# A change to a kernel

A Trainium2 kernel in Tile. Each change is traced through the code before it is run; then its result is given, and at the end why.

## The inputs

From the reference program:

~~~python
kernel_name = 'mk_decoder_preln_d1_seqx_r4_360aa9'
~~~

The reference program's inputs, by name, type and shape:

~~~text
x: float32 [8, 112, 512]
ctx_2048: float32 [8, 375, 512]
L0_attn_Wqkv_w: float32 [1536, 512]
L0_attn_Wqkv_b: float32 [1536]
L0_xattn_ln_w: float32 [512]
L0_xattn_ln_b: float32 [512]
L0_xattn_wq: float32 [2048, 512]
L0_xattn_wq_scale: float32 []
L0_xattn_q_in_scale: float32 [512]
L0_xattn_wqx: float32 [2048, 512]
L0_xattn_wqx_scale: float32 []
L0_xattn_qx_in_scale: float32 [512]
L0_xattn_wk: float32 [1024, 512]
L0_xattn_wk_scale: float32 []
L0_xattn_k_in_scale: float32 [512]
L0_xattn_wv: float32 [1024, 512]
L0_xattn_wv_scale: float32 []
L0_xattn_v_in_scale: float32 [512]
L0_xattn_w_kv_x: float32 [2048, 512]
L0_xattn_qln_w: float32 [128]
L0_xattn_qln_b: float32 [128]
L0_xattn_kln_w: float32 [128]
L0_xattn_kln_b: float32 [128]
L0_xattn_qxln_w: float32 [128]
L0_xattn_qxln_b: float32 [128]
L0_xattn_kxln_w: float32 [128]
L0_xattn_kxln_b: float32 [128]
L0_xattn_wproj: float32 [512, 4096]
L0_xattn_proj_w_scale: float32 []
L0_xattn_proj_in_scale: float32 []
L0_xattn_proj_smooth: float32 [4096]
L0_ffn_w_gate_up: float32 [4096, 512]
L0_ffn_w_proj: float32 [512, 2048]
~~~

## The kernel

This version passes the check below. Parts that the changes do not touch are left out, as marked.

~~~python
from contextlib import ExitStack
import ml_dtypes
import numpy as np
import concourse.bass as bass
import concourse.tile as tile
from concourse import mybir
# ... lines 7 to 12 stand in the diff
ALU = mybir.AluOpType
AX = mybir.AxisListType
P = 128
B, S, H = 8, 112, 512
HB = B // 2
SH = HB * S
KC = H // P
SC, NJ, CJ = 375, 3, 125
LN_EPS = 1e-5
# ... lines 22 to 27 stand in the diff
def decoder_layer(
    ctx: ExitStack,
    tc: tile.TileContext,
    x: bass.AP,
    ctxT: bass.AP,
    vecs: bass.AP,
    vbias: bass.AP,
    rope: bass.AP,
    wqkv: bass.AP,
    wattn: bass.AP,
    wgu: bass.AP,
    wdown: bass.AP,
    out: bass.AP,
):
# ... lines 42 to 62 stand in the diff
        xs.append(t)
    for b in range(HB):
        nc.sync.dma_start(out=xs[b], in_=x[b])
    vec = const.tile([P, NV], F32, tag="vec", name="vec")
    nc.sync.dma_start(out=vec, in_=vecs)
    w_qk = [load_w(wqkv[0]), load_w(wqkv[1])]
    tab = const.tile([P, 4, S], F32, tag="tab", name="tab")
    nc.sync.dma_start(out=tab, in_=rope)
    for b in range(HB, B):
        nc.sync.dma_start(out=xs[b], in_=x[b])
    w_v = load_w(wqkv[2])
    vb = const.tile([S, H], F32, tag="vb", name="vb")
    nc.sync.dma_start(out=vb, in_=vbias.partition_broadcast(S))
    ident = const.tile([P, P], F32, tag="ident", name="ident")
    make_identity(nc, ident)
    mask = const.tile([S, S], F32, tag="mask", name="mask")
    make_causal_mask(nc, mask, -10000.0)
    expo = const.tile([P, 16], F32, tag="expo", name="expo")
    nc.gpsimd.memset(expo, -0.5)
    ones1 = const.tile([P, 1], F32, tag="ones1", name="ones1")
# ... lines 83 to 107 stand in the diff
        mv = sm(2)
# ... lines 109 to 148 stand in the diff
        a2 = st.enter_context(tc.tile_pool(name="a2", bufs=2))
        hT = a1.tile([P, KC, B * S], F32, tag="hT", name="hT")
        for half in range(2):
            hs = []
            for i in range(HB):
# ... lines 154 to 167 stand in the diff
                )
            qb = a2.tile([P, HB, S], F32, tag="qb", name=uid("qb"))
            nc.scalar.activation(
                qb.rearrange("p b s -> p (b s)"), pq[:, :SH], AF.Identity, bias=col(V_QKB + oc)
            )
            sw = a2.tile([P, HB, S], F32, tag="sw", name=uid("sw"))
# ... lines 174 to 176 left out
            t = 2 * (oc // 4)
            c = tab[:, t : t + 1, :].to_broadcast([P, HB, S])
            s = tab[:, t + 1 : t + 2, :].to_broadcast([P, HB, S])
            d = a1.tile([P, HB, S], F32, tag=f"qk{half}_{oc}", name=f"qk{half}_{oc}")
            nc.gpsimd.tensor_tensor(qb, qb, c, ALU.mult)
            nc.vector.tensor_tensor(sw, sw, s, ALU.mult)
            nc.gpsimd.tensor_tensor(d, qb, sw, ALU.add)
            qk[half, oc] = d
        def scores(b):
            half, i = divmod(b, HB)
            pv = ps()
            for k in range(KC):
# ... lines 189 to 195 stand in the diff
            v = a2.tile([S, 16, 33], F32, tag="v", name=uid("v"))
            nc.gpsimd.memset(v[:, :, 32:33], 1.0)
            nc.vector.tensor_tensor(
                v[:, :, 0:32],
                pv[:S, :].rearrange("p (h d) -> p h d", d=32),
                vb.rearrange("p (h d) -> p h d", d=32),
                ALU.add,
            )
            banks = [ps() for _ in range(4)]
            for oc in range(4):
                for r in range(4):
                    rows = slice(32 * r, 32 * r + 32)
                    nc.tensor.matmul(
                        banks[r][:S, oc * S : (oc + 1) * S],
                        lhsT=qk[half, oc][rows, i, :],
                        rhs=qk[half, 4 + oc][rows, i, :],
# ... lines 212 to 215 left out
            for r in range(4):
                p = a2.tile([S, 4, S], F32, tag="p", name=uid("p"), bufs=6)
                nc.vector.tensor_tensor(
                    p,
                    banks[r][:S, :SH].rearrange("p (h t) -> p h t", t=S),
                    mask.rearrange("p (o t) -> p o t", o=1).to_broadcast([S, 4, S]),
                    ALU.add,
                )
                nm = sm(4)
                nc.vector.tensor_reduce(nm[:S], p, AX.X, ALU.max, negate=True)
                nc.gpsimd.tensor_tensor(
                    p, p, nm[:S].rearrange("p (h o) -> p h o", o=1).to_broadcast([S, 4, S]), ALU.add
                )
                nc.scalar.activation(p, p, AF.Exp)
                ps_.append(p)
            return v, ps_
        def turned(b, v, ps_):
            pts = []
            for r in range(4):
                tp = ps()
                for oc in range(4):
                    nc.tensor.transpose(
                        tp[:S, oc * S : (oc + 1) * S], ps_[r][:, oc, :], ident[:S, :S]
                    )
                pt = a2.tile([S, 4, S], F32, tag="pt", name=uid("pt"), bufs=4)
                src = tp[:S, :SH].rearrange("p (h t) -> p h t", t=S)
                if r % 2:
                    nc.vector.tensor_copy(pt, src)
                else:
                    nc.scalar.copy(pt, src)
                pts.append(pt)
            return v, pts
        def attended(b, v, pts):
            for g in range(2):
                po = ps()
                for j in range(8):
                    h = 8 * g + j
                    nc.tensor.matmul(
                        po[:S, 33 * j : 33 * j + 33],
# ... lines 255 to 259 left out
                po3 = po[:S, : 8 * 33].rearrange("p (h d) -> p h d", d=33)
                ri = sm(8)
                ri3 = ri[:S].rearrange("p (h o) -> p h o", o=1)
                nc.vector.reciprocal(ri3, po3[:, :, 32:33])
                o = a2.tile([S, 8, 32], F32, tag="o", name=uid("o"))
                nc.vector.tensor_tensor(
                    o, po3[:, :, 0:32], ri3.to_broadcast([S, 8, 32]), ALU.mult
                )
                xg = xs[b][:, g * 256 : (g + 1) * 256]
                nc.gpsimd.tensor_tensor(xg, xg, o.rearrange("p h d -> p (h d)"), ALU.add)
# ... lines 270 to 278 stand in the diff
                attended(b - 1, *pts)
# ... lines 280 to 321 stand in the diff
                nc.tensor.transpose(
# ... lines 323 to 421 stand in the diff
                        pp[:S, j * S : (j + 1) * S],
                        lhsT=qT[:, j * S : (j + 1) * S],
                        rhs=kT[:, (j // 2) * S : (j // 2 + 1) * S],
# ... lines 425 to 452 stand in the diff
                        po[:, g * 2 * S : (g + 1) * 2 * S],
                        lhsT=v[:, g * P : (g + 1) * P],
                        rhs=pT[:, g * 2 * S : (g + 1) * 2 * S],
                        start=True,
# ... lines 457 to 497 stand in the diff
                    for j in range(NJ):
                        nc.tensor.transpose(
                            tp[:, j * CJ : (j + 1) * CJ],
# ... lines 501 to 513 stand in the diff
                        pp[:S, :SC],
                        lhsT=qT[:, j * S : (j + 1) * S],
                        rhs=kT[:, j // 2, :],
# ... lines 517 to 535 stand in the diff
                    for h in range(4):
                        nc.tensor.transpose(
                            tp[:CJ, h * S : (h + 1) * S],
                            p[:, h, j * CJ : (j + 1) * CJ],
                            ident[:S, :S],
# ... lines 541 to 547 stand in the diff
                        nc.tensor.matmul(
                            po[:, g * 2 * S : (g + 1) * 2 * S],
                            lhsT=vx[:, j, g * P : (g + 1) * P],
                            rhs=pT[:, j, g * 2 * S : (g + 1) * 2 * S],
                            start=(j == 0),
# ... lines 553 to 620 stand in the diff
        for blk in range(2):
            for half in range(2):
                cols = slice(half * SH, (half + 1) * SH)
                pair = []
# ... lines 625 to 643 stand in the diff
                    s2_ = f2.tile([P, SH], F32, tag="s2", name=uid("s2"))
                    nc.scalar.activation(s2_, d, AF.Square)
                    nc.gpsimd.tensor_tensor(sq[:, cols], sq[:, cols], s2_, ALU.add)
        if u % 2:
            if u + 1 < NU:
                wg = weights("gu", u + 1)
            last = u == NU - 1
            if last:
                pr = ps()
                for b in range(B):
# ... lines 654 to 656 left out
                        rhs=ones1,
                        start=True,
                        stop=True,
                    )
                rstd = rsqrt(pr[:S, 0:B], B, S, RMS_EPS, 1.0 / FF)
# ... lines 662 to 674 stand in the diff
                    nc.vector.tensor_tensor(ys[b], ys[b], po[:S, :], ALU.add)
                if last:
                    nc.vector.scalar_tensor_tensor(
                        ys[b], ys[b], rstd[:S, b : b + 1], xs[b], ALU.mult, ALU.add
                    )
                    nc.sync.dma_start(out=out[b], in_=ys[b])
def kernel(**inputs):
    import concourse.bacc as bacc
    from concourse.bass_utils import run_bass_kernel_spmd
    a = {k: np.asarray(v) for k, v in inputs.items()}
    def X(name):
# ... lines 686 to 688 left out
    def by_input(w):
        return w.reshape(-1, 512, KC, P).transpose(0, 3, 2, 1)
# ... lines 691 to 695 left out
    vecs = np.concatenate(
        [columns(qkvb[:1024]), columns(X("ln_w")), columns(X("ln_b"))]
        + [columns(X(n + "_in_scale")) for n in ("q", "k", "v", "qx")]
        + [columns(X(n)) for n in ("qln_w", "qln_b", "kln_w", "kln_b")]
        + [columns(X(n)) for n in ("qxln_w", "qxln_b", "kxln_w", "kxln_b")]
        + [columns(X("proj_smooth"))]
        + [
            np.broadcast_to(X(n).reshape(1, 1), (P, 1))
# ... lines 704 to 708 left out
    kv = by_input(beside(X("wk"), X("wv")))
    kvx = by_input(beside(X("w_kv_x")[:1024], X("w_kv_x")[1024:]))
    wattn = np.concatenate(
        [np.stack([wq, kv, wp[:4]], 1), np.stack([wqx, kvx, wp[4:]], 1)], 0
    )
    gu = a["L0_ffn_w_gate_up"]
# ... lines 715 to 743 left out
~~~

## The check

Each version is built for the chip and then run in the instruction-level simulator with its race detector on. The run must end, and the outputs must be finite and agree with the reference within bounds. A version can fail by a data race, a semaphore race, a deadlock, NaN or inf, wrong values, a read of memory that it has not written, or a refusal by the build. The simulator fills memory that was never written with NaN and refuses most reads of bytes that still belong to an earlier tile. Tile gives a tile its slot at its first write; tiles of one tag take their slots in the order in which the code first writes them, while other ready work may be reordered; a deadlock over slots is found when the kernel is built.

## Change 1, to the kernel above

~~~diff
--- before.py
+++ after.py
@@ -7,6 +7,7 @@
 from concourse._compat import with_exitstack
 from concourse.masks import make_causal_mask, make_identity
 F32 = mybir.dt.float32
+F32R = mybir.dt.float32r
 BF = mybir.dt.bfloat16
 U16 = mybir.dt.uint16
 AF = mybir.ActivationFunctionType
@@ -22,6 +23,7 @@
 RMS_EPS = float(2.0**-23)
 FF = 2048
 CLIP = float(np.float32(ml_dtypes.bfloat16(1e-8)))
+ISD = float(P) ** -0.5
 V_QKB, V_LNW, V_LNB, V_INS, V_HLN, V_SM, V_SC = 0, 8, 12, 16, 32, 40, 72
 NV = 78
 @with_exitstack
@@ -42,21 +44,29 @@
     nc = tc.nc
     const = ctx.enter_context(tc.tile_pool(name="const", bufs=1))
     xpool = ctx.enter_context(tc.tile_pool(name="x", bufs=1))
-    wpool = ctx.enter_context(tc.tile_pool(name="w", bufs=6))
+    wpool = ctx.enter_context(tc.tile_pool(name="w", bufs=12))
     small = ctx.enter_context(tc.tile_pool(name="small", bufs=6))
-    psum = ctx.enter_context(tc.tile_pool(name="psum", bufs=8, space=bass.MemoryType.PSUM))
+    banks8 = ctx.enter_context(ExitStack())
+    psum = banks8.enter_context(tc.tile_pool(name="psum", bufs=8, space=bass.MemoryType.PSUM))
+    attention = ctx.enter_context(ExitStack())
+    hlpool = attention.enter_context(tc.tile_pool(name="hl", bufs=32))
     count = [0]
     def uid(s):
         count[0] += 1
         return f"{s}_{count[0]}"
-    def ps():
-        return psum.tile([P, 512], F32, tag="ps", name=uid("ps"))
+    def ps(tag="ps", bufs=None):
+        return psum.tile([P, 512], F32, tag=tag, name=uid(tag), bufs=bufs)
+    def pa():
+        return ps("pa", 4)
     def sm(n, dt=F32):
         return small.tile([P, n], dt, tag=f"sm{n}", name=uid("sm"))
-    def load_w(src):
-        w = wpool.tile([P, KC, 512], F32, tag="w", name=uid("w"))
-        nc.sync.dma_start(out=w, in_=src)
-        return w
+    def load_w(src, pool=None, tag="w"):
+        ws = []
+        for k in range(KC):
+            w = (pool or wpool).tile([P, 512], F32, tag=tag, name=uid(tag))
+            nc.sync.dma_start(out=w, in_=src[:, k, :])
+            ws.append(w)
+        return ws
     xs = []
     for b in range(B):
         t = xpool.tile([S, H], F32, tag=f"x{b}", name=f"x{b}")
@@ -83,25 +93,44 @@
     nc.gpsimd.memset(ones1, 1.0)
     gones = const.tile([P, P], BF, tag="gones", name="gones")
     nc.gpsimd.memset(gones, 0.0)
-    nc.gpsimd.memset(gones[0:64, 0:64], 1.0)
-    nc.gpsimd.memset(gones[64:128, 64:128], 1.0)
+    nc.gpsimd.memset(gones[0:64, 0:64], 1.0 / 128.0)
+    nc.gpsimd.memset(gones[64:128, 64:128], 1.0 / 128.0)
     rins = const.tile([P, 16], F32, tag="rins", name="rins")
     nc.vector.reciprocal(rins, vec[:, V_INS : V_INS + 16])
     rsm = const.tile([P, 32], F32, tag="rsm", name="rsm")
     nc.vector.reciprocal(rsm, vec[:, V_SM : V_SM + 32])
+    nc.vector.tensor_scalar_mul(rsm[:, 0:16], rsm[:, 0:16], vec[:, V_SC + 2 : V_SC + 3])
     psc = const.tile([P, 1], F32, tag="psc", name="psc")
     nc.vector.tensor_mul(psc, vec[:, V_SC + 5 : V_SC + 6], vec[:, V_SC + 4 : V_SC + 5])
+    epsc = const.tile([P, 4], F32, tag="epsc", name="epsc")
+    nc.vector.tensor_mul(epsc, vec[:, V_SC : V_SC + 4], vec[:, V_SC : V_SC + 4])
+    nc.vector.reciprocal(epsc, epsc)
+    nc.vector.tensor_scalar_mul(epsc, epsc, LN_EPS)
+    sgn = const.tile([P, 4], F32, tag="sgn", name="sgn")
+    nc.vector.tensor_scalar(sgn, vec[:, V_SC : V_SC + 4], 0.0, 2.0, ALU.is_ge, ALU.mult)
+    nc.vector.tensor_scalar_add(sgn, sgn, -1.0)
+    hln = const.tile([P, 8], F32, tag="hln", name="hln")
+    for i, (sg, f) in enumerate(((0, ISD), (None, ISD), (1, 1.0), (None, 1.0), (3, ISD), (None, ISD), (None, 1.0), (None, 1.0))):
+        v = vec[:, V_HLN + i : V_HLN + i + 1]
+        if sg is None:
+            nc.vector.tensor_scalar_mul(hln[:, i : i + 1], v, f)
+        else:
+            nc.vector.tensor_scalar(hln[:, i : i + 1], v, sgn[:, sg : sg + 1], f, ALU.mult, ALU.mult)
     def col(i):
         return vec[:, i : i + 1]
+    def hcol(i):
+        return hln[:, i : i + 1]
+    def power(ve, n, rows):
+        r = sm(n)
+        nc.gpsimd.tensor_tensor(r[:rows], ve[:rows], expo[:rows, :n], ALU.pow)
+        return r
     def rsqrt(var, n, rows, eps, scale=None):
         ve = sm(n)
         if scale is None:
             nc.vector.tensor_scalar_add(ve[:rows], var, eps)
         else:
             nc.vector.tensor_scalar(ve[:rows], var, scale, eps, ALU.mult, ALU.add)
-        r = sm(n)
-        nc.gpsimd.tensor_tensor(r[:rows], ve[:rows], expo[:rows, :n], ALU.pow)
-        return r
+        return power(ve, n, rows)
     def layernorm(dst, src):
         st = sm(6)
         nc.vector.bn_stats(st[:S], src)
@@ -109,40 +138,68 @@
         nc.vector.bn_aggr(mv[:S], st[:S])
         r = rsqrt(mv[:S, 1:2], 1, S, LN_EPS)
         nc.vector.tensor_scalar(dst, src, mv[:S, 0:1], r[:S], ALU.subtract, ALU.mult)
-    def head_norms(parts):
+    def head_stats(parts, groups):
         rows, n = parts[0].shape[0], len(parts)
         mv = small.tile([P, n, 2], F32, tag=f"mv{n}", name=uid("mv"))
         for i, a in enumerate(parts):
             st = sm(6)
             nc.vector.bn_stats(st[:rows], a)
             nc.vector.bn_aggr(mv[:rows, i, :], st[:rows])
-        r = rsqrt(mv[:rows, :, 1], n, rows, LN_EPS)
-        for i, a in enumerate(parts):
-            nc.vector.tensor_scalar(
-                a, a, mv[:rows, i, 0:1], r[:rows, i : i + 1], ALU.subtract, ALU.mult
-            )
-    def fp8_round(pool, y, dst, n, last):
-        y16 = pool.tile([P, n], BF, tag="f8y", name=uid("y16"))
-        nc.vector.tensor_scalar(y16, y, 448.0, -448.0, ALU.min, ALU.max)
-        pw = pool.tile([P, n], U16, tag="f8p", name=uid("pw"))
-        nc.vector.tensor_single_scalar(pw, y16.bitcast(U16), 0x7F80, ALU.bitwise_and)
+        ve = sm(n)
+        at = 0
+        for m, eps in groups:
+            eps = eps if isinstance(eps, float) else eps[:rows]
+            nc.vector.tensor_scalar_add(ve[:rows, at : at + m], mv[:rows, at : at + m, 1], eps)
+            at += m
+        r = power(ve, n, rows)
+        nm = sm(n)
+        nc.vector.scalar_tensor_tensor(nm[:rows], mv[:rows, :, 0], -1.0, r[:rows], ALU.mult, ALU.mult)
+        return r, nm
+    def normalise(dst, src, r, nm, i):
+        rows = src.shape[0]
+        nc.scalar.activation(
+            dst, src, AF.Identity, bias=nm[:rows, i : i + 1], scale=r[:rows, i : i + 1]
+        )
+    def fp8_bounds(pool, y16, n):
+        nc.vector.tensor_scalar(y16, y16, 448.0, -448.0, ALU.min, ALU.max)
         big = pool.tile([P, n], BF, tag="f8m", name=uid("big"))
-        nc.vector.tensor_scalar(big, pw.bitcast(BF), 2.0**-6, 1.5 * 2.0**20, ALU.max, ALU.mult)
+        nc.vector.tensor_scalar(big, y16, 1.5 * 2.0**-6, 2.0**20, ALU.abs_max, ALU.mult)
+        return big
+    def fp8_round(pool, y16, dst, n, last):
+        big = fp8_bounds(pool, y16, n)
         t = pool.tile([P, n], F32, tag="f8t", name=uid("f8t"))
         nc.gpsimd.tensor_tensor(t, y16, big, ALU.add)
         last.tensor_tensor(dst, t, big, ALU.subtract)
-    def transposed_half(src, half, dst, w=None, b=None):
+    def transposed_half(src, half, sink):
         for k in range(KC):
             tp = ps()
             for i in range(HB):
                 nc.tensor.transpose(
                     tp[:, i * S : (i + 1) * S], src[i][:, k * P : (k + 1) * P], ident[:S, :S]
                 )
-            d = dst[:, k, half * SH : (half + 1) * SH]
-            if w is None:
-                nc.scalar.copy(d, tp[:, :SH])
+            sink(k, tp[:, :SH])
+    raws, split = {}, {}
+    def load_step(s, what):
+        raws[s, what] = load_w(wattn[s, what])
+    def split_chunk(s, what, k):
+        w = raws[s, what][k]
+        hi = hlpool.tile([P, 512], F32R, tag="hl", name=uid("hi"))
+        lo = hlpool.tile([P, 512], F32R, tag="hl", name=uid("lo"))
+        if what == 2:
+            nc.scalar.copy(hi, w)
+            nc.gpsimd.tensor_tensor(lo, w, hi.bitcast(F32), ALU.subtract)
+        else:
+            if what == 0:
+                cuts = [(slice(0, 512), 0 if s < 4 else 3)]
             else:
-                nc.vector.tensor_scalar(d, tp[:, :SH], col(w + k), col(b + k), ALU.mult, ALU.add)
+                cuts = [(slice(0, 256), 1), (slice(256, 512), 2)]
+            for cut, m in cuts:
+                c = col(V_INS + 4 * m + k)
+                nc.scalar.activation(hi[:, cut], w[:, cut], AF.Copy, scale=c)
+                nc.vector.scalar_tensor_tensor(
+                    lo[:, cut], w[:, cut], c, hi[:, cut].bitcast(F32), ALU.mult, ALU.subtract
+                )
+        split.setdefault((s, what), []).append((hi, lo))
     HALVES = [(h % 32 + 16) % 32 for h in range(32)]
     with ExitStack() as st:
         a1 = st.enter_context(tc.tile_pool(name="a1", bufs=1))
@@ -154,14 +211,15 @@
                 h = a2.tile([S, H], F32, tag="h", name=uid("h"), bufs=4)
                 layernorm(h, xs[half * HB + i])
                 hs.append(h)
-            transposed_half(hs, half, hT)
+            cols = slice(half * SH, (half + 1) * SH)
+            transposed_half(hs, half, lambda k, tp: nc.scalar.copy(hT[:, k, cols], tp))
         qk = {}
         def project_qk(half, oc):
             pq = ps()
             for k in range(KC):
                 nc.tensor.matmul(
                     pq[:, :SH],
-                    lhsT=w_qk[oc // 4][:, k, (oc % 4) * P : (oc % 4 + 1) * P],
+                    lhsT=w_qk[oc // 4][k][:, (oc % 4) * P : (oc % 4 + 1) * P],
                     rhs=hT[:, k, half * SH : (half + 1) * SH],
                     start=(k == 0),
                     stop=(k == KC - 1),
@@ -189,7 +247,7 @@
                 nc.tensor.matmul(
                     pv[:S, :],
                     lhsT=hT[:, k, b * S : (b + 1) * S],
-                    rhs=w_v[:, k, :],
+                    rhs=w_v[k],
                     start=(k == 0),
                     stop=(k == KC - 1),
                 )
@@ -270,9 +328,15 @@
         for half in range(2):
             for oc in (0, 4, 1, 5, 2, 6, 3, 7):
                 project_qk(half, oc)
-        w_next = [load_w(wattn[0, j]) for j in range(3)]
+        load_step(0, 0)
+        load_step(0, 1)
         wait = None
         for b in range(B + 1):
+            if 3 <= b < 7:
+                split_chunk(0, 0, b - 3)
+                split_chunk(0, 1, b - 3)
+            elif b == 7:
+                load_step(0, 2)
             pts = turned(b - 1, *wait) if wait else None
             wait = scores(b) if b < B else None
             if pts:
@@ -280,42 +344,36 @@
     with ExitStack() as outer:
         q1 = outer.enter_context(tc.tile_pool(name="q1", bufs=1))
         w2 = outer.enter_context(tc.tile_pool(name="w2", bufs=2))
-        xqx = q1.tile([P, KC, B * S], F32, tag="xqx", name="xqx")
-        def project_out(b, w, cq):
+        xqx16 = q1.tile([P, KC, B * S], BF, tag="xqx16", name="xqx16")
+        def both(out_, lhsT, parts, cut, first, last):
+            for i, part in enumerate(parts):
+                nc.tensor.matmul(
+                    out_, lhsT=lhsT, rhs=part[:, cut], start=first and i == 0, stop=last and i == 1
+                )
+        def project_out(s, b, cq):
             po = ps()
             for j in range(4):
-                nc.tensor.matmul(
-                    po[:S, :],
-                    lhsT=cq[:, j * S : (j + 1) * S],
-                    rhs=w[2][:, j, :],
-                    start=(j == 0),
-                    stop=(j == 3),
-                )
+                both(po[:S, :], cq[:, j * S : (j + 1) * S], split[s, 2][j], slice(0, 512), j == 0, j == 3)
             nc.vector.scalar_tensor_tensor(xs[b], po[:S, :], psc[:S], xs[b], ALU.mult, ALU.add)
         def quantised(po, head):
-            y = w2.tile([P, 4, S], F32, tag="f8x", name=uid("y"))
+            y = w2.tile([P, 4, S], BF, tag="f8y", name=uid("y"))
             nc.vector.tensor_tensor(
                 y,
                 po[:, :SH].rearrange("p (h s) -> p h s", s=S),
                 rsm[:, head : head + 4].rearrange("p (h o) -> p h o", o=1).to_broadcast([P, 4, S]),
                 ALU.mult,
             )
-            cq = w2.tile([P, SH], F32, tag="cq", name=uid("cq"))
+            cq = w2.tile([P, SH], F32R, tag="cq", name=uid("cq"))
             fp8_round(w2, y.rearrange("p h s -> p (h s)"), cq, SH, nc.gpsimd)
             return cq
-        def project_q(b, w, xq, scale, pool):
-            pq = ps()
+        def project_q(s, b, xq):
+            pq = pa()
             for k in range(KC):
-                nc.tensor.matmul(
-                    pq[:S, :],
-                    lhsT=xq[:, k, b * S : (b + 1) * S],
-                    rhs=w[0][:, k, :],
-                    start=(k == 0),
-                    stop=(k == KC - 1),
-                )
-            q = pool.tile([S, 512], F32, tag="q", name=uid("q"))
-            nc.scalar.activation(q, pq[:S, :], AF.Identity, scale=vec[:S, scale : scale + 1])
-            return q
+                both(
+                    pq[:S, :], xq[:, k, b * S : (b + 1) * S], split[s, 0][k], slice(0, 512),
+                    k == 0, k == KC - 1,
+                )
+            return pq
         def turn_q(q, ln, pool):
             tp = ps()
             for j in range(4):
@@ -323,99 +381,104 @@
                     tp[:, j * S : (j + 1) * S], q[:, j * P : (j + 1) * P], ident[:S, :S]
                 )
             qT = pool.tile([P, SH], F32, tag="qT", name=uid("qT"))
-            nc.scalar.activation(qT, tp[:, :SH], AF.Identity, bias=col(ln + 1), scale=col(ln))
+            nc.scalar.activation(qT, tp[:, :SH], AF.Identity, bias=hcol(ln + 1), scale=hcol(ln))
             return qT
-        def run(first, stages, extra=None):
-            nonlocal w_next
-            project, turn, score, turn_p, attend = stages
-            items = [(c, b) for c in range(4) for b in range(B)]
+        def run(first, stages, extra, early):
+            project, normed, turn, score, weigh, turn_p, attend = stages
+            items = [(first + c, b) for c in range(4) for b in range(B)]
             n = len(items)
-            ws, st1, st2, st3 = {}, {}, {}, {}
+            at = {}
             for i in range(n + 3):
+                if i < n:
+                    s, b = items[i]
+                    extra(s, b)
+                    at[i] = project(s, b)
+                if 0 <= i - 3 < n:
+                    project_out(*items[i - 3], at.pop(i - 3))
+                if 0 <= i - 2 < n:
+                    t2 = turn_p(at[i - 2])
                 if 0 <= i - 1 < n:
-                    t1 = turn(*st1.pop(i - 1))
-                if i < n:
-                    c, b = items[i]
-                    if b == 0:
-                        ws[c] = w_next
-                    if b == 3 and first + c < 7:
-                        w_next = [load_w(wattn[first + c + 1, j]) for j in range(3)]
-                    st1[i] = project(b, ws[c])
-                    if extra:
-                        extra(c, b)
+                    t = turn(at[i - 1])
+                if i < n and early:
+                    at[i] = normed(at[i])
                 if 0 <= i - 2 < n:
-                    t2 = turn_p(*st2.pop(i - 2))
-                if 0 <= i - 3 < n:
-                    c, b = items[i - 3]
-                    project_out(b, ws[c], st3.pop(i - 3))
+                    at[i - 2] = quantised(attend(t2), 4 * items[i - 2][0])
                 if 0 <= i - 1 < n:
-                    st2[i - 1] = score(*t1)
-                if 0 <= i - 2 < n:
-                    po = attend(*t2)
-                    st3[i - 2] = quantised(po, 4 * (first + items[i - 2][0]))
-        def quantise(lnT, m, k, half, dst):
-            y = w2.tile([P, SH], F32, tag="f8x", name=uid("y"))
-            src = lnT[:, k, half * SH : (half + 1) * SH]
-            nc.vector.tensor_scalar_mul(y, src, rins[:, 4 * m + k : 4 * m + k + 1])
-            r = w2.tile([P, SH], F32, tag="f8r", name=uid("f8r"))
-            fp8_round(w2, y, r, SH, nc.vector)
-            nc.scalar.activation(
-                dst[:, k, half * SH : (half + 1) * SH], r, AF.Copy, scale=col(V_INS + 4 * m + k)
-            )
+                    at[i - 1] = weigh(score(t))
+                if i < n and not early:
+                    at[i] = normed(at[i])
         with ExitStack() as st:
             s1 = st.enter_context(tc.tile_pool(name="s1", bufs=1))
+            xq = [s1.tile([P, KC, B * S], F32R, tag=f"xq{m}", name=f"xq{m}") for m in range(3)]
+            with ExitStack() as st0:
+                s0 = st0.enter_context(tc.tile_pool(name="s0", bufs=2))
+                for half in range(2):
+                    hs = []
+                    for i in range(HB):
+                        h = s0.tile([S, H], F32, tag="h", name=uid("h"), bufs=4)
+                        layernorm(h, xs[half * HB + i])
+                        layernorm(h, h)
+                        hs.append(h)
+                    cols = slice(half * SH, (half + 1) * SH)
+                    def quantise(k, tp):
+                        ln = s0.tile([P, SH], F32, tag="ln", name=uid("ln"))
+                        nc.vector.tensor_scalar(
+                            ln, tp, col(V_LNW + k), col(V_LNB + k), ALU.mult, ALU.add
+                        )
+                        for m in range(4):
+                            y = s0.tile([P, SH], BF, tag="y", name=uid("y"), bufs=4)
+                            nc.scalar.activation(
+                                y, ln, AF.Copy, scale=rins[:, 4 * m + k : 4 * m + k + 1]
+                            )
+                            dst = (xq[m] if m < 3 else xqx16)[:, k, cols]
+                            fp8_round(s0, y, dst, SH, nc.vector)
+                    transposed_half(hs, half, quantise)
             s2 = st.enter_context(tc.tile_pool(name="s2", bufs=2))
-            lnT = s1.tile([P, KC, B * S], F32, tag="lnT", name="lnT")
-            xq = [s1.tile([P, KC, B * S], F32, tag=f"xq{m}", name=f"xq{m}") for m in range(3)]
-            for half in range(2):
-                hs = []
-                for i in range(HB):
-                    h = s2.tile([S, H], F32, tag="h", name=uid("h"), bufs=4)
-                    layernorm(h, xs[half * HB + i])
-                    layernorm(h, h)
-                    hs.append(h)
-                transposed_half(hs, half, lnT, V_LNW, V_LNB)
-                for m in range(3):
-                    for k in range(KC):
-                        quantise(lnT, m, k, half, xq[m])
-            def project(b, w):
-                q = project_q(b, w, xq[0], V_SC, s2)
-                pkv = ps()
+            banks8.close()
+            psum = outer.enter_context(tc.tile_pool(name="psum4", bufs=4, space=bass.MemoryType.PSUM))
+            def project(s, b):
+                pq = project_q(s, b, xq[0])
+                pkv = pa()
                 for m in range(2):
                     for k in range(KC):
-                        nc.tensor.matmul(
+                        both(
                             pkv[:S, m * 256 : (m + 1) * 256],
-                            lhsT=xq[1 + m][:, k, b * S : (b + 1) * S],
-                            rhs=w[1][:, k, m * 256 : (m + 1) * 256],
-                            start=(k == 0),
-                            stop=(k == KC - 1),
+                            xq[1 + m][:, k, b * S : (b + 1) * S],
+                            split[s, 1][k],
+                            slice(m * 256, (m + 1) * 256),
+                            k == 0,
+                            k == KC - 1,
                         )
+                r, nm = head_stats(
+                    [pq[:S, j * P : (j + 1) * P] for j in range(4)]
+                    + [pkv[:S, j * P : (j + 1) * P] for j in range(2)],
+                    [(4, epsc[:, 0:1]), (2, epsc[:, 1:2])],
+                )
+                return pq, pkv, r, nm
+            def normed(a):
+                pq, pkv, r, nm = a
+                q = s2.tile([S, 512], F32, tag="q", name=uid("q"))
                 kk = s2.tile([S, 256], F32, tag="k", name=uid("k"))
-                nc.scalar.activation(
-                    kk, pkv[:S, 0:256], AF.Identity, scale=vec[:S, V_SC + 1 : V_SC + 2]
-                )
                 v = s2.tile([S, 256], F32, tag="v", name=uid("v"), bufs=3)
-                nc.scalar.activation(
-                    v, pkv[:S, 256:512], AF.Identity, scale=vec[:S, V_SC + 2 : V_SC + 3]
-                )
-                head_norms(
-                    [q[:, j * P : (j + 1) * P] for j in range(4)]
-                    + [kk[:, j * P : (j + 1) * P] for j in range(2)]
-                )
+                for j in range(4):
+                    normalise(q[:, j * P : (j + 1) * P], pq[:S, j * P : (j + 1) * P], r, nm, j)
+                for j in range(2):
+                    normalise(kk[:, j * P : (j + 1) * P], pkv[:S, j * P : (j + 1) * P], r, nm, 4 + j)
+                nc.scalar.copy(v, pkv[:S, 256:512])
                 return q, kk, v
-            def turn(q, kk, v):
-                qT = turn_q(q, V_HLN, s2)
+            def turn(a):
+                q, kk, v = a
+                qT = turn_q(q, 0, s2)
                 tp = ps()
                 for j in range(2):
                     nc.tensor.transpose(
                         tp[:, j * S : (j + 1) * S], kk[:, j * P : (j + 1) * P], ident[:S, :S]
                     )
                 kT = s2.tile([P, 2 * S], F32, tag="kT", name=uid("kT"))
-                nc.vector.tensor_scalar(
-                    kT, tp[:, : 2 * S], col(V_HLN + 2), col(V_HLN + 3), ALU.mult, ALU.add
-                )
+                nc.vector.tensor_scalar(kT, tp[:, : 2 * S], hcol(2), hcol(3), ALU.mult, ALU.add)
                 return qT, kT, v
-            def score(qT, kT, v):
+            def score(a):
+                qT, kT, v = a
                 pp = ps()
                 for j in range(4):
                     nc.tensor.matmul(
@@ -425,28 +488,35 @@
                         start=True,
                         stop=True,
                     )
-                pp3 = pp[:S, :SH].rearrange("p (h t) -> p h t", t=S)
-                mx = sm(4)
-                nc.vector.tensor_reduce(mx[:S], pp3, AX.X, ALU.max)
+                nm = sm(4)
+                nc.vector.tensor_reduce(
+                    nm[:S], pp[:S, :SH].rearrange("p (h t) -> p h t", t=S), AX.X, ALU.max, negate=True
+                )
                 p = s2.tile([S, 4, S], F32, tag="p", name=uid("p"))
-                bc = mx[:S].rearrange("p (h o) -> p h o", o=1).to_broadcast([S, 4, S])
-                nc.vector.tensor_tensor(p, pp3, bc, ALU.subtract)
-                nc.scalar.activation(p, p, AF.Exp, scale=float(P) ** -0.5)
                 sums = sm(4)
-                nc.vector.tensor_reduce(sums[:S], p, AX.X, ALU.add)
+                for j in range(4):
+                    nc.scalar.activation(
+                        p[:, j, :], pp[:S, j * S : (j + 1) * S], AF.Exp,
+                        bias=nm[:S, j : j + 1], accum_out=sums[:S, j : j + 1],
+                    )
+                return p, sums, v
+            def weigh(a):
+                p, sums, v = a
                 ri = sm(4)
                 nc.vector.reciprocal(ri[:S], sums[:S])
-                bc = ri[:S].rearrange("p (h o) -> p h o", o=1).to_broadcast([S, 4, S])
+                bc = ri[:S].rearrange("p (h o) -> p h o", o=1).to_broadcast([S, 4, p.shape[2]])
                 nc.gpsimd.tensor_tensor(p, p, bc, ALU.mult)
                 return p, v
-            def turn_p(p, v):
+            def turn_p(a):
+                p, v = a
                 tp = ps()
                 for j in range(4):
                     nc.tensor.transpose(tp[:S, j * S : (j + 1) * S], p[:, j, :], ident[:S, :S])
                 pT = s2.tile([S, SH], F32, tag="pT", name=uid("pT"))
                 nc.scalar.copy(pT, tp[:S, :SH])
                 return pT, v
-            def attend(pT, v):
+            def attend(a):
+                pT, v = a
                 po = ps()
                 for g in range(2):
                     nc.tensor.matmul(
@@ -457,41 +527,75 @@
                         stop=True,
                     )
                 return po
-            def quantise_qx(c, b):
-                if c == 2:
-                    quantise(lnT, 3, b % KC, b // KC, xqx)
-            run(0, (project, turn, score, turn_p, attend), quantise_qx)
+            def extra(s, b):
+                if b == 0:
+                    if s:
+                        for k in range(KC):
+                            split_chunk(s, 1, k)
+                elif b <= 2:
+                    if b == 1:
+                        load_step(s + 1, 0)
+                        if s < 3:
+                            load_step(s + 1, 1)
+                    for k in range(2 * b - 2, 2 * b):
+                        split_chunk(s, 2, k)
+                elif b == 3:
+                    load_step(s + 1, 2)
+                else:
+                    split_chunk(s + 1, 0, b - 4)
+            run(0, (project, normed, turn, score, weigh, turn_p, attend), extra, False)
         with ExitStack() as st:
             s1 = st.enter_context(tc.tile_pool(name="c1", bufs=1))
             s2 = st.enter_context(tc.tile_pool(name="c2", bufs=2))
-            ct = []
+            cts, wx = {}, {}
+            def load_ct(i):
+                t = s1.tile([P, KC, SC], F32, tag="ct", name=uid("ct"), bufs=3)
+                nc.sync.dma_start(out=t, in_=ctxT[i % B])
+                cts[i] = t
+            wx[4] = load_w(wattn[4, 1], s1, "wx")
+            for i in range(2):
+                load_ct(i)
+            xqx = s1.tile([P, KC, B * S], F32R, tag="xqx", name="xqx")
             for b in range(B):
-                t = s1.tile([P, KC, SC], F32, tag=f"ct{b}", name=f"ct{b}")
-                nc.sync.dma_start(out=t, in_=ctxT[b])
-                ct.append(t)
-            def project(b, w):
-                q = project_q(b, w, xqx, V_SC + 3, s2)
-                kx = s2.tile([CJ, NJ, 256], F32, tag="k", name=uid("k"))
-                vx = s2.tile([CJ, NJ, 256], F32, tag="v", name=uid("v"), bufs=3)
+                cols = slice(b * S, (b + 1) * S)
+                nc.vector.tensor_copy(xqx[:, :, cols], xqx16[:, :, cols])
+            def project(s, b):
+                pq = project_q(s, b, xqx)
+                ct = cts.pop((s - 4) * B + b)
+                pkvs = []
                 for j in range(NJ):
-                    pkv = ps()
+                    pkv = pa()
                     for k in range(KC):
                         nc.tensor.matmul(
                             pkv[:CJ, :],
-                            lhsT=ct[b][:, k, j * CJ : (j + 1) * CJ],
-                            rhs=w[1][:, k, :],
+                            lhsT=ct[:, k, j * CJ : (j + 1) * CJ],
+                            rhs=wx[s][k],
                             start=(k == 0),
                             stop=(k == KC - 1),
                         )
-                    nc.scalar.copy(kx[:, j, :], pkv[:CJ, 0:256])
-                    nc.scalar.copy(vx[:, j, :], pkv[:CJ, 256:512])
-                head_norms([q[:, j * P : (j + 1) * P] for j in range(4)])
-                head_norms(
-                    [kx[:, j, g * P : (g + 1) * P] for j in range(NJ) for g in range(2)]
-                )
+                    pkvs.append(pkv)
+                q = head_stats([pq[:S, j * P : (j + 1) * P] for j in range(4)], [(4, epsc[:, 3:4])])
+                kv = head_stats(
+                    [pkvs[j][:CJ, g * P : (g + 1) * P] for j in range(NJ) for g in range(2)],
+                    [(6, LN_EPS)],
+                )
+                return pq, pkvs, q, kv
+            def normed(a):
+                pq, pkvs, qn, kn = a
+                q = s2.tile([S, 512], F32, tag="q", name=uid("q"))
+                kx = s2.tile([CJ, NJ, 256], F32, tag="k", name=uid("k"))
+                vx = s2.tile([CJ, NJ, 256], F32, tag="v", name=uid("v"), bufs=3)
+                for j in range(4):
+                    normalise(q[:, j * P : (j + 1) * P], pq[:S, j * P : (j + 1) * P], *qn, j)
+                for j in range(NJ):
+                    for g in range(2):
+                        cut = slice(g * P, (g + 1) * P)
+                        normalise(kx[:, j, cut], pkvs[j][:CJ, cut], *kn, 2 * j + g)
+                    nc.scalar.copy(vx[:, j, :], pkvs[j][:CJ, 256:512])
                 return q, kx, vx
-            def turn(q, kx, vx):
-                qT = turn_q(q, V_HLN + 4, s2)
+            def turn(a):
+                q, kx, vx = a
+                qT = turn_q(q, 4, s2)
                 kT = s2.tile([P, 2, SC], F32, tag="kT", name=uid("kT"))
                 for g in range(2):
                     tp = ps()
@@ -501,13 +605,12 @@
                             kx[:, j, g * P : (g + 1) * P],
                             ident[:CJ, :CJ],
                         )
-                    nc.vector.tensor_scalar(
-                        kT[:, g, :], tp[:, :SC], col(V_HLN + 6), col(V_HLN + 7), ALU.mult, ALU.add
-                    )
+                    nc.vector.tensor_scalar(kT[:, g, :], tp[:, :SC], hcol(6), hcol(7), ALU.mult, ALU.add)
                 return qT, kT, vx
-            def score(qT, kT, vx):
-                sc = float(P) ** -0.5
+            def score(a):
+                qT, kT, vx = a
                 p = s2.tile([S, 4, SC], F32, tag="p", name=uid("p"))
+                sums = sm(4)
                 for j in range(4):
                     pp = ps()
                     nc.tensor.matmul(
@@ -517,19 +620,14 @@
                         start=True,
                         stop=True,
                     )
-                    mx = sm(1)
-                    nc.vector.tensor_reduce(mx[:S], pp[:S, :SC], AX.X, ALU.max)
                     nm = sm(1)
-                    nc.vector.tensor_scalar_mul(nm[:S], mx[:S], -sc)
-                    sums = sm(1)
+                    nc.vector.tensor_reduce(nm[:S], pp[:S, :SC], AX.X, ALU.max, negate=True)
                     nc.scalar.activation(
-                        p[:, j, :], pp[:S, :SC], AF.Exp, bias=nm[:S], scale=sc, accum_out=sums[:S]
-                    )
-                    ri = sm(1)
-                    nc.vector.reciprocal(ri[:S], sums[:S])
-                    nc.vector.tensor_scalar_mul(p[:, j, :], p[:, j, :], ri[:S])
-                return p, vx
-            def turn_p(p, vx):
+                        p[:, j, :], pp[:S, :SC], AF.Exp, bias=nm[:S], accum_out=sums[:S, j : j + 1]
+                    )
+                return p, sums, vx
+            def turn_p(a):
+                p, vx = a
                 pT = s2.tile([CJ, NJ, SH], F32, tag="pT", name=uid("pT"), bufs=1)
                 for j in range(NJ):
                     tp = ps()
@@ -541,7 +639,8 @@
                         )
                     nc.scalar.copy(pT[:, j, :], tp[:CJ, :SH])
                 return pT, vx
-            def attend(pT, vx):
+            def attend(a):
+                pT, vx = a
                 po = ps()
                 for g in range(2):
                     for j in range(NJ):
@@ -553,68 +652,90 @@
                             stop=(j == NJ - 1),
                         )
                 return po
-            run(4, (project, turn, score, turn_p, attend))
+            def extra(s, b):
+                i = (s - 4) * B + b + 2
+                if i < 4 * B:
+                    load_ct(i)
+                if b <= 2 and b:
+                    for k in range(2 * b - 2, 2 * b):
+                        split_chunk(s, 2, k)
+                if s == 7:
+                    return
+                if b == 1:
+                    load_step(s + 1, 0)
+                elif b == 3:
+                    load_step(s + 1, 2)
+                elif b >= 4:
+                    split_chunk(s + 1, 0, b - 4)
+                    if b == 4:
+                        wx[s + 1] = load_w(wattn[s + 1, 1], s1, "wx")
+            run(4, (project, normed, turn, score, weigh, turn_p, attend), extra, True)
+    attention.close()
+    psum = ctx.enter_context(tc.tile_pool(name="psum8", bufs=8, space=bass.MemoryType.PSUM))
     f1 = ctx.enter_context(tc.tile_pool(name="f1", bufs=1))
     f2 = ctx.enter_context(tc.tile_pool(name="f2", bufs=2))
     NU = FF // 256
-    def ternary(raw, dst):
-        for k in range(4):
-            w = f2.tile([P, 512], BF, tag="tw", name=uid("tw"))
-            nc.scalar.copy(w, raw[:, k, :])
-            aw = f2.tile([P, 512], BF, tag="ta", name=uid("ta"))
-            nc.vector.tensor_single_scalar(
-                aw.bitcast(U16), w.bitcast(U16), 0x7FFF, ALU.bitwise_and
-            )
-            pg = ps()
-            nc.tensor.matmul(pg, lhsT=gones, rhs=aw, start=True, stop=True)
-            g = f2.tile([P, 512], BF, tag="tg", name=uid("tg"))
-            nc.vector.tensor_scalar(g, pg, 1.0 / 64.0, CLIP, ALU.mult, ALU.max)
-            on = f2.tile([P, 512], BF, tag="to", name=uid("to"))
-            nc.vector.scalar_tensor_tensor(on, g, 257.0 / 512.0, aw, ALU.mult, ALU.is_lt)
-            wh = f2.tile([P, 512], BF, tag="th", name=uid("th"))
-            nc.vector.tensor_tensor(wh, on, g, ALU.mult)
-            nc.vector.scalar_tensor_tensor(
-                wh.bitcast(U16), w.bitcast(U16), 0x8000, wh.bitcast(U16),
-                ALU.bitwise_and, ALU.bitwise_or,
-            )
-            nc.vector.tensor_tensor(wh, wh, w, ALU.subtract)
-            nc.vector.tensor_tensor(wh, wh, w, ALU.add)
-            nc.scalar.copy(dst[:, k, :], wh)
-    raws = {}
+    def ternary(w, dst):
+        wh = f2.tile([P, 512], BF, tag="tw", name=uid("tw"))
+        nc.scalar.activation(wh, w, AF.Copy, scale=0.5)
+        aw = f2.tile([P, 512], BF, tag="ta", name=uid("ta"))
+        nc.scalar.activation(aw, w, AF.Abs)
+        pg = ps()
+        nc.tensor.matmul(pg, lhsT=gones, rhs=aw, start=True, stop=True)
+        g = f2.tile([P, 512], BF, tag="tg", name=uid("tg"))
+        nc.vector.tensor_scalar_max(g, pg, CLIP / 2.0)
+        th = f2.tile([P, 512], BF, tag="th", name=uid("th"))
+        nc.vector.tensor_tensor(th, g, aw, ALU.is_lt)
+        nc.vector.tensor_tensor(th, th, g, ALU.mult)
+        nc.vector.scalar_tensor_tensor(
+            th.bitcast(U16), wh.bitcast(U16), 0x8000, th.bitcast(U16),
+            ALU.bitwise_and, ALU.bitwise_or,
+        )
+        nc.gpsimd.tensor_tensor(th, th, wh, ALU.subtract)
+        nc.gpsimd.tensor_tensor(th, th, wh, ALU.add)
+        nc.scalar.activation(dst, th, AF.Copy, scale=2.0)
     order = []
     for u in range(NU):
         order.append(("gu", u))
         if u % 2:
             order.append(("down", u // 2))
     loaded = [0]
+    fraws = {}
     def load_next():
         if loaded[0] < len(order):
             what, i = order[loaded[0]]
             loaded[0] += 1
-            raws[what, i] = load_w(wgu[i] if what == "gu" else wdown[i])
+            fraws[what, i] = load_w(wgu[i] if what == "gu" else wdown[i])
     for _ in range(3):
         load_next()
     def weights(what, i):
-        d = f2.tile([P, 4, 512], F32, tag=f"wf_{what}", name=uid("wf"), bufs=2 if what == "gu" else 1)
-        ternary(raws.pop((what, i)), d)
+        d = f2.tile([P, 4, 512], F32R, tag=f"wf_{what}", name=uid("wf"))
+        for k, w in enumerate(fraws.pop((what, i))):
+            ternary(w, d[:, k, :])
         load_next()
         return d
+    def parted(pool, tag, src, dst):
+        nc.scalar.copy(dst[0], src)
+        nc.vector.tensor_tensor(dst[1], src, dst[0].bitcast(F32), ALU.subtract)
     wg = weights("gu", 0)
-    hT = f1.tile([P, KC, B * S], F32, tag="h3T", name="h3T")
+    hT = [f1.tile([P, KC, B * S], F32R, tag=f"h3T{m}", name=f"h3T{m}") for m in range(2)]
     for half in range(2):
         hs = []
         for i in range(HB):
             h = f2.tile([S, H], F32, tag="h", name=uid("h"), bufs=4)
             layernorm(h, xs[half * HB + i])
             hs.append(h)
-        transposed_half(hs, half, hT)
+        cols = slice(half * SH, (half + 1) * SH)
+        transposed_half(
+            hs, half, lambda k, tp: parted(f2, "h", tp, [hT[0][:, k, cols], hT[1][:, k, cols]])
+        )
     sq = f1.tile([P, B * S], F32, tag="sq", name="sq")
     ys = [f1.tile([S, H], F32, tag=f"y{b}", name=f"y{b}") for b in range(B)]
     hid = None
     for u in range(NU):
         wcur = wg
         if u % 2 == 0:
-            hid = f2.tile([P, 4, B * S], F32, tag="hid", name=uid("hid"))
+            hid = [f2.tile([P, 4, B * S], F32R, tag=f"hid{m}", name=uid("hid")) for m in range(2)]
             wg = weights("gu", u + 1)
         else:
             wd = weights("down", u // 2)
@@ -625,19 +746,19 @@
                 for m in range(2):
                     pp = ps()
                     for k in range(KC):
-                        nc.tensor.matmul(
-                            pp[:, :SH],
-                            lhsT=wcur[:, k, m * 256 + blk * P : m * 256 + (blk + 1) * P],
-                            rhs=hT[:, k, cols],
-                            start=(k == 0),
-                            stop=(k == KC - 1),
-                        )
+                        for part in range(2):
+                            nc.tensor.matmul(
+                                pp[:, :SH],
+                                lhsT=wcur[:, k, m * 256 + blk * P : m * 256 + (blk + 1) * P],
+                                rhs=hT[part][:, k, cols],
+                                start=(k == 0 and part == 0),
+                                stop=(k == KC - 1 and part == 1),
+                            )
                     pair.append(pp)
-                sg = f2.tile([P, SH], F32, tag="sg", name=uid("sg"))
-                nc.scalar.activation(sg, pair[0][:, :SH], AF.Sigmoid)
-                nc.vector.tensor_tensor(sg, sg, pair[0][:, :SH], ALU.mult)
-                d = hid[:, 2 * (u % 2) + blk, cols]
-                nc.vector.tensor_tensor(d, sg, pair[1][:, :SH], ALU.mult)
+                d = f2.tile([P, SH], F32, tag="sg", name=uid("sg"))
+                nc.scalar.activation(d, pair[0][:, :SH], AF.Silu)
+                nc.vector.tensor_tensor(d, d, pair[1][:, :SH], ALU.mult)
+                parted(f2, "hid", d, [t[:, 2 * (u % 2) + blk, cols] for t in hid])
                 if u == 0 and blk == 0:
                     nc.scalar.activation(sq[:, cols], d, AF.Square)
                 else:
@@ -662,13 +783,14 @@
             for b in range(B):
                 po = ps()
                 for k in range(4):
-                    nc.tensor.matmul(
-                        po[:S, :],
-                        lhsT=hid[:, k, b * S : (b + 1) * S],
-                        rhs=wd[:, k, :],
-                        start=(k == 0),
-                        stop=(k == 3),
-                    )
+                    for part in range(2):
+                        nc.tensor.matmul(
+                            po[:S, :],
+                            lhsT=hid[part][:, k, b * S : (b + 1) * S],
+                            rhs=wd[:, k, :],
+                            start=(k == 0 and part == 0),
+                            stop=(k == 3 and part == 1),
+                        )
                 if u == 1:
                     nc.vector.tensor_copy(ys[b], po[:S, :])
                 else:
~~~

### Trace

**Step 1. Inventory, in diff order.**
- Names `F32R` and `ISD` are added.
- Pools: `w` goes from 6 tiles of 8 KiB to 12 of 2 KiB. The `psum` pool can be closed early. `hl` has 32 slots of 2 KiB. `ps` takes a tag and bufs, and `pa` uses tag `pa` with 4. `load_w(src, pool, tag)` now makes KC tiles.
- Constants: `gones` holds 1/128, `rsm` is scaled, and `epsc`, `sgn`, `hln` are new.
- `head_stats`, `normalise`, new `fp8_round`, `transposed_half` with a sink, `load_step`, `split_chunk`.
- Phase A: per-chunk weights, with splits at b = 3..6 and a load at b = 7.
- `both`, `project_out`, `quantised`, `project_q` and `run` are reworked.
- Self attention: `xq` F32R, pool `s0`, `psum4`, stages `normed` and `weigh`, and `extra`.
- Cross attention: `ct` with 3 slots, `wx` in `c1`, `xqx`, and its own `extra`.
- FFN: `psum8`, new `ternary`, F32R pairs for `hT` and `hid`, `Silu`.

**Step 2. Does `w` with 12 slots hold at the start?** `w_qk` takes 8 and `w_v` takes 4. `load_step(0, 0)` and `load_step(0, 1)` take the 8 of `w_qk`, whose readers `project_qk` are all written earlier. At b = 7 `load_step(0, 2)` needs 4. The chunks of (0,0) and (0,1) were read by the splits at b = 3..6, and `scores(7)` reads `w_v` without needing the new load. In `run(0)`, s = 0, b = 1 loads 8 while (0,2) holds 4, making 12. The last read of (0,2) is at b = 2, and b = 3 takes 4. For s = 1, b = 1, the raws (1,0) and (1,1) are gone by b = 0. No slot waits on a later reader.

**Step 3. Does `hl` with 32 slots hold?** After phase A 16 are used. i = 1, 2 add 8 for (0,2), and i = 4..7 add 8 for (1,0), making 32. At i = 8 `split_chunk(1, 1, k)` needs 8, and the first 16 were last read by `project(0, 7)` at i = 7. At i = 9, 10 (1,2) takes the other 8, while (0,2) lives to `project_out` of item 7 at i = 10. From i = 12, (2,0) takes those. The last trip, s = 3, only replaces (3,1) by nothing new and splits (4,0) into the slots of (2,2). The ring closes with exactly 32.

**Step 4. PSUM.** `banks8.close()` precedes `psum4` with `bufs=4`. Tag `ps` has 4 banks and `pa` 4, which is 8 of 2 KiB. The closure `ps` reads the rebound name `psum`. Self attention holds two `pa` tiles per item until `normed`. Cross attention takes `pq` and three `pkv`, all 4, but `normed(at[i])` drains them in the same trip before the next `project`. The bank count holds.

**Step 5. Operand legality.** Is F32R mixed with F32 in a matmul? `both` pairs `xq` or `cq` (F32R) with `hi`/`lo` (F32R), and `wcur` with `hT[part]` is F32R on both sides. The `wx` matmul pairs F32 `ct` with F32 `wx`. GpSimd must not touch PSUM: its inputs, `y16`, `big`, `th`, `p` and `w` among them, are all SBUF tiles. `parted` has one PSUM input, `src`, and the Trainium skill's PSUM page allows VectorE at most one.

**Step 6. Space in the cross phase, bytes per partition.** Const is about 5792, x 16384, w 24576, hl 65536, small about 1536: 113824. `xqx16` 7168 and w2 (f8y 1792, f8m 1792, f8t 3584, cq 3584) 10752 make 17920. c1: ct 3 × 6016 = 18048, wx at the pool's `bufs=1` 2048, xqx 14336: 34432. c2: 4096 + 6144 + 9216 + 3584 + 6016 + 12032 + 5376 = 46464. The total is 212640 against about 212800 (about 208 KiB). It fits by about 200, with one slot for `wx`.

**Step 7. Space in the FFN.** hid 57344, wf 32768, h3T 28672, sq 3584, ys 16384, h 8192, ternary tags 8192, sg and s2 7168: 162304. The base without hl is 48288. The sum 210592 leaves about 2200.

**Step 8. Is one slot enough for `wx`?** The pool is `s1 = st.enter_context(tc.tile_pool(name="c1", bufs=1))`. The call is `wx[4] = load_w(wattn[4, 1], s1, "wx")`, and the loop runs

`w = (pool or wpool).tile([P, 512], F32, tag=tag, name=uid(tag))`
`nc.sync.dma_start(out=w, in_=src[:, k, :])`

four times. `tile` gets no `bufs`, so tag `wx` has one slot. This differs from `ct`, which passes `bufs=3`, and from the default `wpool` with 12.
- k = 0: `wx[4][0]` gets the slot at its DMA.
- k = 1: `wx[4][1]` needs the same slot, so its DMA waits until every reader of `wx[4][0]` is done.

The readers are `rhs=wx[s][k]` in `project(4, b)`, for j = 0..2 and b = 0..7. The last reader of chunk 0 is at b = 7, j = 2, k = 0. The first reader of chunk 1 is at b = 0, j = 0, k = 1, the second matmul of the first accumulation.

**Step 9. Can anything break that circle?** The k = 1 matmul of b = 0 needs the chunk 1 DMA. That DMA needs chunk 0 released, which needs the matmul of b = 7. Could PE work be reordered so that all k = 0 matmuls go first? Each (b, j) group has its own `pa` tile, and there are 4 `pa` banks. `pq` and three `pkv` of b = 0 hold all four until `normed`, which needs finished sums. So b = 1's `pq` gets no bank until b = 0's chunk 1 has been read. Reordering does not help, and the circle is closed by slots on every schedule. Within b = 0, j = 1 and j = 2 also read chunk 0, but releasing needs b = 7.

**Step 10. Remaining places.** Later loads `wx[s + 1]` at b = 4 repeat the same pattern. The 3-slot `ct` ring loads item i + 2 while i and i + 1 are live, which suffices. Tile `v` with `bufs=3` holds items i, i-1, i-2. `cq` with 2 holds i-3 and i-2. `xqx16` is fully written in `quantise` (m = 3) for both halves before the copy to `xqx`. None of these adds a fault.

**Step 11. Weighing.** The one certain fault is the four-chunk weight in a one-slot tag. It does not depend on timing and should be met as the scheduler assigns slots, before any value exists. The tight space sum is the only rival, and it comes out as fitting. The forecast is a deadlock over the `wx` slot, found at the build.

Verdict before the run: it deadlocks (chance of passing: 3 in 100).

### Result

The version deadlocked.

~~~text
DeadlockException: Deadlock detected!
Tile wx_1702_6027 (needed by I-6028, InstDMACopy from kernel.py::67) is waiting for a slot of tag 'wx' of pool 'c1' (bufs=1); all of that tag's slots are held by wx_1701_6025.
Tile ct_1733_6132 (needed by I-6133, InstDMACopy from kernel.py::553) is waiting for a slot of tag 'ct' of pool 'c1' (bufs=3); all of that tag's slots are held by ct_1705_6033, ct_1706_6035, ct_1707_6046.
Tile pa_1743_6159 (needed by I-6160, InstMatmult from kernel.py::569) is waiting for a slot of tag 'pa' of pool 'psum4' (bufs=4); all of that tag's slots are held by pa_1709_6057, pa_1710_6062, pa_1711_6067, pa_1742_6150.
Tile hi_2339_8081 (needed by I-8083, InstActivation from kernel.py::198) is waiting for a slot of tag 'hl' of pool 'hl' (bufs=32); all of that tag's slots are held by hi_1539_5429, hi_1573_5552, hi_1607_5675, hi_1641_5798, hi_1734_6134, hi_1736_6138, hi_1784_6279, hi_1786_6283, hi_1895_6633, hi_1953_6819, hi_2007_6997, hi_2061_7175, hi_2167_7527, hi_2169_7531, hi_2227_7717, hi_2229_7721, lo_1540_5430, lo_1574_5553, lo_1608_5676, lo_1642_5799, lo_1735_6135, lo_1737_6139, lo_1785_6280, lo_1787_6284, lo_1896_6634, lo_1954_6820, lo_2008_6998, lo_2062_7176, lo_2168_7528, lo_2170_7532, lo_2228_7718, [cut]
Tile w_2727_9347 (needed by I-9348, InstDMACopy from kernel.py::67) is waiting for a slot of tag 'w' of pool 'w' (bufs=12); all of that tag's slots are held by w_2171_7535, w_2172_7537, w_2173_7539, w_2174_7541, w_2283_7899, w_2284_7901, w_2285_7903, w_2286_7905, w_2615_8983, w_2616_8985, w_2617_8987, w_2618_8989.
If the tiles on a line above must be live at the same time, raise bufs= for their tag or give some of them another tag.
  line 863, in kernel: with tile.TileContext(nc) as tc:
~~~

## Trying a fix

Steps 8 and 9 found it: `wx_1702_6027` waits in pool `c1` (bufs=1) behind `wx_1701_6025`; the other lines follow from that circle. A repair needs KC slots for `wx`. By step 6's sum, 6144 more bytes overrun by about 5950, so `ct` and `kT` must shrink.

~~~diff
--- before.py
+++ after.py
@@ -64,5 +64,7 @@
         ws = []
         for k in range(KC):
-            w = (pool or wpool).tile([P, 512], F32, tag=tag, name=uid(tag))
+            w = (pool or wpool).tile(
+                [P, 512], F32, tag=tag, name=uid(tag), bufs=KC if pool else None
+            )
             nc.sync.dma_start(out=w, in_=src[:, k, :])
             ws.append(w)
@@ -550,5 +552,5 @@
             cts, wx = {}, {}
             def load_ct(i):
-                t = s1.tile([P, KC, SC], F32, tag="ct", name=uid("ct"), bufs=3)
+                t = s1.tile([P, KC, SC], F32, tag="ct", name=uid("ct"), bufs=2)
                 nc.sync.dma_start(out=t, in_=ctxT[i % B])
                 cts[i] = t
@@ -597,5 +599,5 @@
                 q, kx, vx = a
                 qT = turn_q(q, 4, s2)
-                kT = s2.tile([P, 2, SC], F32, tag="kT", name=uid("kT"))
+                kT = s2.tile([P, 2, SC], F32, tag="kT", name=uid("kT"), bufs=1)
                 for g in range(2):
                     tp = ps()
~~~

Four `wx` slots hold a whole step, and the next step's chunks wait only for readers that need none of them. Two `ct` slots let item i + 2 load once `project` of item i is done; `kT` is read within its own trip. The sum becomes 212640 + 6144 - 6016 - 3008 = 209760, leaving about 3100. The risks are a value error or a race that the deadlock hid; they weigh less than the slot argument. Chance of passing: 80 in 100.

The patched version was refused by the build.

~~~text
DOES NOT COMPILE: (TensorScalarPtr: I-1536)Source Kernel "kernel:"File "kernel.py",line 168 [INTERNAL_ERROR] [NCC_IXCG864] ISA check failed
 6# 0x000056080163459B in bin/walrus_driver
[cut]
~~~

### A second try, on top of the first

The first fault is gone: the build reports no deadlock, and another fault that it hid now shows. The ISA check refuses the `TensorScalarPtr` I-1536 at line 168. The old message puts the `hi` activation at line 198; counting back, and adding the two lines of the first patch, line 168 is `nc.vector.tensor_scalar(big, y16, 1.5 * 2.0**-6, 2.0**20, ALU.abs_max, ALU.mult)` in `fp8_bounds`. Change 1 put it in place of a mask followed by `ALU.max, ALU.mult`, so `ALU.abs_max` is likely what is refused. A repair must supply the magnitude otherwise: clear the sign bit of `y16` with `ALU.bitwise_and`, then take `max` and `mult`, both forms the passing version ran. No other printed line uses `abs_max`.

~~~diff
--- before.py
+++ after.py
@@ -166,5 +166,8 @@
         nc.vector.tensor_scalar(y16, y16, 448.0, -448.0, ALU.min, ALU.max)
         big = pool.tile([P, n], BF, tag="f8m", name=uid("big"))
-        nc.vector.tensor_scalar(big, y16, 1.5 * 2.0**-6, 2.0**20, ALU.abs_max, ALU.mult)
+        nc.vector.tensor_single_scalar(
+            big.bitcast(U16), y16.bitcast(U16), 0x7FFF, ALU.bitwise_and
+        )
+        nc.vector.tensor_scalar(big, big, 1.5 * 2.0**-6, 2.0**20, ALU.max, ALU.mult)
         return big
     def fp8_round(pool, y16, dst, n, last):
~~~

Mask 0x7FFF leaves the magnitude of each bf16 element, so `max` and `mult` give the value `abs_max` was meant to give, in the same tile and with no more space. Both instruction forms passed the build before the change. What is new is `bitcast` on the rearranged view in `quantised`, and the in-place write of `big`, as the clamp of `y16` already does. The F32R outputs and the values have not been tried yet and carry most of the risk. Chance of passing: 70 in 100.

The patched version passed the check.

The run confirms that the slot and space changes and the mask together get past the build and keep the values within bounds; the version was not run on a chip. It cures both faults for the check. The first try's "`ct` and `kT` must shrink" is too strong: `ct` alone gives 212768, under about 212800, so the `kT` cut is not proven needed. The `ct` lookahead of two items and the second `kT` slot are given up. No hunk of the first patch was tested alone.

## Why change 1 failed

The first rule is that tiles of one tag need separate slots where an earlier tile's last read cannot come before a later tile's first read. Here chunk 0 is read again for every `j` and `b`, while the first accumulation already needs chunk 1. It comes from the code's counts and the deadlock message. Before the change one `[P, KC, 512]` tile held all four chunks, so a tag with one slot could not split them. On a chip this fault cannot be met, since the build stops first.

The second rule is that an operation written in the kernel must also pass the ISA check, which runs only once the ordering has succeeded. The refused line used `ALU.abs_max` with `ALU.mult`. Replacing it by a bitwise mask, then `ALU.max` with `ALU.mult`, was the only difference between the refused version and the one that passed. The runs show that this form was refused; they do not show that `abs_max` is refused in every form. The old code was protected because it took the magnitude's exponent with a mask.

On a chip. The build stops while the instructions are being ordered, so no program exists and nothing reaches a chip.

The trace in hindsight. The forecast of a deadlock was right, and step 8 decided it. Step 9 reaches the right closure with one false link: "b = 1's `pq` gets no bank until b = 0's chunk 1 has been read". The `pq` of b = 0 is summed from `split[s, 0]` and has its own `head_stats`, so it needs no `wx` and its bank can be freed. What blocks is the first `pkv` of b = 1: the three `pkv` tiles of b = 0 keep their banks, and the `pq` of b = 1 likely keeps the fourth.

Steps 6 and 7 recount to 212640 and 210592. Step 11 sees one certain fault and names the space sum as "the only rival". The trace lists the new `fp8_round` in step 1, but step 5 weighs only dtypes and PSUM access, so the refused `ALU.abs_max` line went unexamined. The deadlock hid it until the first patch. The patched version mends both.

To carry over. When a change splits one loaded tile into several tiles of one tag, count the tiles that still have reads to come when the next one is first read, and compare that with the tag's slots in every pool the loader is called with. Chunks that are read again by later accumulations all count; a chunk whose last read comes before the next chunk is needed does not. A default pool with enough slots does not cover a call that passes another pool. Check each newly used ALU operation as well, since a deadlock can hide a later refusal by the build.
